# A change to a kernel

A Trainium2 kernel in raw Bass. Each change is traced through the code before it is run; then its result is given, and at the end why.

## The inputs

From the reference program:

~~~python
kernel_name = 'mk_gnn_resnorm_d2_gnn_r32_424d79'
~~~

The reference program's inputs, by name, type and shape:

~~~text
x: float32 [3125, 128]
src: int32 [100000]
dst: int32 [100000]
edge_type_9: int32 [100000]
L0_gnn_W_msg: float32 [128, 128]
L0_gnn_b_msg: float32 [128]
L0_gnn_edge_embed: float32 [9, 128]
L0_gnn_W_ih: float32 [384, 128]
L0_gnn_W_hh: float32 [384, 128]
L0_gnn_b_ih: float32 [384]
L0_gnn_b_hh: float32 [384]
L1_gnn_w_self1: float32 [128, 256]
L1_gnn_w_neigh1: float32 [128, 256]
L1_gnn_b1: float32 [256]
L1_gnn_w_self2: float32 [256, 128]
L1_gnn_w_neigh2: float32 [256, 128]
L1_gnn_b2: float32 [128]
~~~

## The kernel

This version passes the check below. Parts that the changes do not touch are left out, as marked.

~~~python
import concourse.bass as bass
from concourse import mybir
from contextlib import ExitStack
N, E, F, H2, NTYPE = 3125, 100000, 128, 256, 9
P = 128
TILES = -(-N // P)
LAST = N - (TILES - 1) * P
LASTW = 64
DW = (TILES - 1) * P + LASTW
CHUNKS = -(-E // P)
FULL = E // P
TAIL = E - FULL * P
U = 6
V = U // 2
SHARES = ((0, 1, 2), (3, 4, 5), (6, 7))
LEAST = len(SHARES)
BATCHES = -(-CHUNKS // U)
assert BATCHES + LEAST < 1 << 10 and LEAST * TILES < BATCHES
LAG = 3
DIVIDE = -(-(1 << 16) // U)
assert all(n * DIVIDE >> 16 == n // U for n in range(CHUNKS + U)) and (CHUNKS + U) * DIVIDE < 1 << 24
CP = CHUNKS + LEAST * U
assert (BATCHES + LEAST - 1) * U <= CP
DIGITS, GROUPS, BITS = 8, 3, 3
MAIN = GROUPS * P
assert DIGITS * BITS <= 24 and DIGITS * GROUPS == TILES - 1
SPAN = MAIN + (LAST + -LAST % 4)
TURNED = MAIN + P
WIDE = SPAN + NTYPE
ROW = WIDE + -WIDE % 4
RING = 4
PLANES = TURNED + (RING - 1) * MAIN
PAD_DST = 4000
CENTER = N // 2
NC = TILES // 4
PARTS = 3
CUTS = (0, 9, 18, TILES)
EARLY = 4
EARLY_BANKS = (2, 3, 5, 6)
EARLY_CUTS = (0, 7, 13, 19, TILES)
SCRATCH = 2048
def graph_kernel(nc, x, xT, dst_c, dst_t, src_c, src_t, typ_c, typ_t, wmsgT, bmsg, embed, wihT, whhT,
                 bgate, wself1, wneigh1, b1, wself2, wneigh2, b2, x1_dram, y_dram, res_dram, out):
    fp32, bf16, fp16 = mybir.dt.float32, mybir.dt.bfloat16, mybir.dt.float16
    i32, u32 = mybir.dt.int32, mybir.dt.uint32
    ALU, ACT, AX = mybir.AluOpType, mybir.ActivationFunctionType, mybir.AxisListType
    SIZE = {fp32: 4, i32: 4, u32: 4, bf16: 2, fp16: 2}
    ds = bass.ds
    ctx = ExitStack()
    top = [nc.sbuf_base + (-nc.sbuf_base) % 32]
    def nbytes(shape, dt):
        n = SIZE[dt]
        for s in shape[1:]:
            n *= s
        return n + (-n) % 32
    def place(region, name, shape, dt):
        t = nc.alloc_sbuf_tensor_at(name, shape, dt, offset=region[0])
        region[0] += nbytes(shape, dt)
        return t
    def region(size):
        at = top[0]
        top[0] += size + (-size) % 32
        return at
    def sb(name, shape, dt):
        return place(top, name, shape, dt)
    part_bytes = TILES * PARTS * F * 2
    AT_at = region(TILES * DW * 2)
    AT = place([AT_at], "AT", [P, TILES, DW], bf16)
    A_at, B_at, W_at = region(part_bytes), region(part_bytes), region(CP * NTYPE * 2 + TURNED * 4 + 64)
    D_again = AT[:, TILES - 1 - U:TILES - 1, (TILES - 2) * P:(TILES - 1) * P]
    r = [A_at]
    digits = place(r, "digits", [P, PLANES], i32)
    packedT = place(r, "packedT", [P, TURNED], i32)
    S = place(r, "S", [P, U, ROW], bf16)
    D = place(r, "D", [P, U, P], bf16)
    dst2 = place(r, "dst2", [P, CP, 2], fp16)
    assert r[0] <= A_at + part_bytes
    sums_at = A_at + part_bytes - 5 * 2048
    assert all(sums_at + 2048 * (q - 1) >= A_at + 4 * PARTS * F * 2 * q for q in range(1, 6))
    sums = [place([sums_at + 2048 * n], f"sums_{n + 1}", [P, 512], fp32) for n in range(5)]
    late_x = {n: place([at], f"x_{n}", [P, 512], fp32) for n, at in ((1, sums_at - 2048), (3, sums_at + 2048), (5, B_at))}
    r = [AT_at]
    raw_dst, raw_src, raw_typ = (place(r, n, [P, CP], i32) for n in ("raw_dst", "raw_src", "raw_typ"))
    last_i = place(r, "last_i", [TILES, CHUNKS], i32)
    src_high = place(r, "src_high", [P, CP], i32)
    src_low = place(r, "src_low", [P, CP], i32)
    src_digit = place(r, "src_digit", [P, CP], i32)
    typ_h = place(r, "typ_h", [P, CP], fp16)
    passed = place(r, "passed", [TILES, CHUNKS], bf16)
    bmsg_b, emb_s = (place(r, n, [NTYPE, F], fp32) for n in ("bmsg_b", "emb_s"))
# ... lines 91 to 94 left out
    T = place(r, "T", [P, NTYPE, CP], bf16)
    packed = place(r, "packed", [P, TURNED], fp32)
    x1p = place([A_at], "x1p", [P, TILES, PARTS, F], bf16)
    xp = place([B_at], "xp", [P, TILES, PARTS, F], bf16)
    slot = [place([W_at + 2048 * k], f"slot{k}", [P, 512], fp32) for k in range(8)]
    assert W_at + 8 * 2048 <= top[0]
    iota_at = top[0]
    iota_h = sb("iota_h", [P, SPAN], fp16)
    sums.append(place([iota_at], "sums_6", [P, LASTW], fp32))
    tile_off = sb("tile_off", [P, TILES + 1], fp32)
    iota_t = sb("iota_t", [P, 2, P], fp16)
    zero = sb("zero", [P, P], bf16)
    Cn = sb("Cn", [P, 4 * (NC + 1), NTYPE], fp32)
    c_stage = sb("c_stage", [P, 4, NTYPE], fp32)
    count = sb("count", [P, TILES, DIGITS], fp32)
    ident = sb("ident", [P, P], fp32)
    ones = sb("ones", [P, P], fp32)
    thr = sb("thr", [TILES, 1], fp32)
    tcol = sb("tcol", [TILES, 1], fp32)
    at_i = sb("at_i", [1, 32], i32)
    spans = sb("spans", [1, 32], fp32)
    plain = sb("plain", [1, 32], fp32)
    words = sb("words", [1, 32], fp32)
    extra = sb("extra", [1, 32], fp32)
    narrow = sb("narrow", [1, 8], fp32)
    entries = sb("entries", [1, 32], i32)
    verdict = sb("verdict", [P, 1], fp32)
    flag = sb("flag", [1, 4], fp32)
    flag_i = sb("flag_i", [1, 4], i32)
    ideg = sb("ideg", [P, TILES], fp32)
    Z_at = region(15 * F * 4)
# ... lines 126 to 161 left out
    with ctx:
        PS = ctx.enter_context(nc.psum_tensor("PS", [P, 8, 512], fp32))
        sems = {}
        def sem(name):
            if name not in sems:
                sems[name] = ctx.enter_context(nc.semaphore(name))
            return sems[name]
# ... lines 169 to 177 left out
        def tile_entry(eng, t):
            entry = eng.value_load(entries[0:1, ds(t, 1)], min_val=0, max_val=(1 << 20) - 1)
            first = (entry & 1023).with_bounds(min_val=0, max_val=BATCHES)
            more = (entry >> 10).with_bounds(min_val=2, max_val=BATCHES)
            return first, more
        def settle(eng, name):
            eng.sem_inc(sem(name), 1)
        def by_twos(q, start, end):
            return q.with_bounds(min_val=start, max_val=end - 2 + (end - start) % 2)
        def first_chunk(b):
            return (b * U).with_bounds(min_val=0, max_val=CP - U)
        def items_until(t, b, h):
            return b * U + t * (U - 1) + V * (h + 1)
        def is_general(eng):
            return eng.value_load(flag_i[0:1, 0:1], min_val=0, max_val=1)
        def general_rows(dve, v, general):
            def call(n):
                with dve.If(general):
                    if n == 0:
                        dve.wait_ge(sem("g_edges_in"), 96)
                        v.tensor_copy(g_dst[:, :], g_dst_i[:, :])
                        v.tensor_scalar(g_typ[:, :], g_typ_i[:, :], 0.0, float(NTYPE - 1), ALU.max, ALU.min).then_inc(sem("g_start"), 1)
                    else:
                        dve.wait_ge(sem("g_copied"), n)
                        v.memset(flag[:, 2:3], 0.0).then_inc(sem("g_start"), 1)
                    dve.wait_ge(sem("g_start"), n + 1)
                    with dve.Fori(0, CHUNKS) as c:
                        dve.wait_ge(sem("g_used"), c + n * CHUNKS)
                        v.tensor_scalar(g_onehot[:, :], g_iota[:, :], g_dst[:, ds(c, 1)], None, ALU.is_equal).then_inc(sem("g_onehot_set"), 1)
                        if n == 0:
                            v.tensor_scalar(g_rows[:, 0:NTYPE], g_iota[:, 0:NTYPE], g_typ[:, ds(c, 1)], None, ALU.is_equal).then_inc(sem("g_types_set"), 1)
                        else:
                            v.tensor_copy(g_idx[:, :], g_src[:, ds(c, 1)]).then_inc(sem("g_idx_set"), 1)
                with dve.Else():
                    dve.nop()
            return call
        def plane(f):
            at = f % RING
            return (TURNED + (at - 1) * MAIN if at else 0, MAIN if f else TURNED)
        def is_dense(t):
            return isinstance(t, int) and t < LAG
        def s_at(q):
            return sums[q - 1] if q else slot[0]
        def x_at(q):
            return late_x[q] if q % 2 else slot[2]
        def sizes(q):
            return (512, P, 4) if q < NC else (LASTW, LASTW, 1)
        block = ctx.enter_context(nc.Block())
        def is_general_after_flag(eng):
            eng.wait_ge(sem("flag_set"), 1)
            return is_general(eng)
        @block.sync
        def _(sp):
# ... lines 231 to 243 left out
            for to, of in matrices:
                sp.dma_start(to, of).then_inc(sem("matrices_in"), 16)
            general = is_general_after_flag(sp)
            with sp.If(general):
                sp.wait_ge(sem("g_pads_set"), 1)
                for ti, m, t in ((g_dst_i, dst_c, dst_t), (g_src, src_c, src_t), (g_typ_i, typ_c, typ_t)):
                    sp.dma_start(ti[:, 0:FULL], m).then_inc(sem("g_edges_in"), 16)
                    sp.dma_start(ti[0:TAIL, FULL:FULL + 1], t).then_inc(sem("g_edges_in"), 16)
            with sp.Else():
                sp.nop()
            def x_load(q):
                if q == 1:
                    sp.wait_ge(sem("digits_stored"), (TILES + 1) * DIGITS)
                elif q == 3:
                    sp.wait_ge(sem("p1_m_sum"), 3)
                elif q == 5:
                    sp.wait_ge(sem("late_out"), 2)
                elif q:
                    sp.wait_ge(sem("p1_y"), q - 1)
                cols = min(512, N - q * 512)
                sp.dma_start(x_at(q)[:, 0:cols], xT[:, q * 512:q * 512 + cols]).then_inc(sem(f"p1_xT_in{q % 2}"), 16)
            def x1_store(q):
                sp.wait_ge(sem("p1_x1"), q + 1)
                if q < NC:
                    sp.dma_start(x1_dram[q * 512:q * 512 + 512, :].rearrange("(t p) f -> p t f", p=P),
                                 slot[6][:, :].rearrange("p (t f) -> p t f", f=F)).then_inc(sem("p1_x1_out"), 16)
                else:
                    sp.dma_start(x1_dram[q * 512:q * 512 + LASTW, :], slot[6][0:LASTW, 0:F]).then_inc(sem("p1_x1_out"), 16)
# ... lines 272 to 278 left out
            def rows_dma(dram, sl, q, last, store, name):
                if last:
                    at, tile_rows = dram[ds(q * 512, LASTW), :], sl[0:LASTW, 0:F]
                else:
                    at = dram[ds(q * 512, 512), :].rearrange("(t p) f -> p t f", p=P)
                    tile_rows = sl[:, :].rearrange("p (t f) -> p t f", f=F)
                to, of = (at, tile_rows) if store else (tile_rows, at)
                sp.dma_start(to, of).then_inc(sem(name), 16)
            def pass2_store(q, last):
                sp.wait_ge(sem("p2_yf"), q + 1)
                rows_dma(y_dram, slot[4], q, last, True, "p2_y_out")
                sp.wait_ge(sem("p2_res"), q + 1)
                rows_dma(res_dram, slot[5], q, last, True, "p2_res_out")
# ... lines 292 to 303 left out
            def rows_in(q, par, last=False):
                if not isinstance(q, int) or q >= 2:
                    sp.wait_ge(sem("p3_sum"), 3 * (q - 1))
                rows_dma(res_dram, slot[par], q, last, False, f"p3_in{par}")
                rows_dma(x1_dram, slot[2 + par], q, last, False, f"p3_in{par}")
            def rows_out(q, par):
                sp.wait_ge(sem("p3_out"), q + 1)
                rows_dma(out, slot[6 + par], q, False, True, f"p3_stored{par}")
# ... lines 312 to 328 left out
        def _(pool):
# ... lines 330 to 345 left out
            def tile_iota(t, par):
                g.tensor_tensor(iota_t[:, par, :], iota_h[:, 0:P], tile_off[:, ds(t, 1)].to_broadcast([P, P]), ALU.add).then_inc(sem("iota_t_set"), 1)
            g.memset(packed[:, SPAN:], 0.0)
            g.memset(xp[:, TILES - 1, :, :], 0.0).then_inc(sem("xp_zeroed"), 1)
# ... lines 350 to 352 left out
            def type_columns(c0, half):
                where = half * V
                g.tensor_copy(S[:, where:where + V, SPAN:WIDE],
                              T[:, :, ds(c0 + where, V)].rearrange("p k c -> p c k")).then_inc(sem("types_placed"), 1)
            for half in range(2):
                type_columns(0, half)
# ... lines 359 to 385 left out
            def gather(call, table_dram):
                with pool.If(general):
                    with pool.Fori(0, CHUNKS) as c:
                        pool.wait_ge(sem("g_idx_set"), c + (call - 1) * CHUNKS + 1)
                        settle(pool, "pool_settled")
                        g.indirect_dma_start(g_rows[:, :], None, table_dram,
                                             bass.IndirectOffsetOnAxis(ap=g_idx[:, 0:1].bitcast(u32), axis=0)).then_inc(sem("g_rows_in"), 16)
                with pool.Else():
                    pool.nop()
            def low_parts(name, target, q, last):
                rows, k = (LASTW, 1) if last else (P, 4)
                full = slot[6 if name == "p1" else 4][0:rows, 0:k * F].rearrange("p (t f) -> p t f", f=F)
                rest = slot[0 if name == "p1" else 7][0:rows, 0:k * F].rearrange("p (t f) -> p t f", f=F)
                hi, mid, low = (target[0:rows, ds(4 * q, k), n, :] for n in range(PARTS))
                pool.wait_ge(sem(f"{name}_hi"), q + 1)
                g.tensor_tensor(rest, full, hi, ALU.subtract).then_inc(sem(f"{name}_rest"), 1)
                pool.wait_ge(sem(f"{name}_mid"), q + 1)
                g.tensor_tensor(low, rest, mid, ALU.subtract).then_inc(sem(f"{name}_low"), 1)
# ... lines 404 to 425 left out
        def _(dve):
            v = nc.vector
            chain = [0]
            def then(ins):
                chain[0] += 1
                ins.then_inc(sem("dve_chain"), 1)
                dve.wait_ge(sem("dve_chain"), chain[0])
            dve.wait_ge(sem("ends_in"), 16)
            dve.wait_ge(sem("consts"), 1)
            v.tensor_scalar(passed[:, 0:FULL], last_i[:, 0:FULL], thr[:, 0:1], None, ALU.is_lt, ALU.add,
                            accum_out=tcol[:, 0:1]).then_inc(sem("tile_columns"), 1)
            dve.wait_ge(sem("table_rows"), 1)
            then(v.tensor_scalar(at_i[:, 0:TILES], PS[0:1, 6, 0:TILES], float(CHUNKS - 1), float(DIVIDE), ALU.min, ALU.mult))
            then(v.tensor_scalar(at_i[:, 0:TILES], at_i[:, 0:TILES], 16, None, ALU.logical_shift_right))
            then(v.tensor_scalar(at_i[:, TILES:TILES + 1], at_i[:, TILES - 1:TILES], 2.0, float(BATCHES - 1), ALU.add, ALU.max))
            then(v.tensor_tensor(spans[:, 0:TILES], at_i[:, 1:TILES + 1], at_i[:, 0:TILES], ALU.subtract))
            v.tensor_reduce(narrow[:, 0:1], spans[:, 0:TILES], AX.X, ALU.min)
            then(v.scalar_tensor_tensor(out=words[:, 0:TILES], in0=spans[:, 0:TILES], scalar=1024.0, in1=at_i[:, 0:TILES], op0=ALU.mult, op1=ALU.add))
            v.tensor_tensor(extra[:, 0:TILES], words[:, 0:TILES], plain[:, 0:TILES], ALU.subtract)
# ... lines 445 to 448 left out
            dve.wait_ge(sem("src_in"), 32)
            v.tensor_scalar(src_high[:, :], raw_src[:, :], 10, 7, ALU.logical_shift_right, ALU.logical_shift_left)
            v.tensor_scalar(src_low[:, :], raw_src[:, :], P - 1, None, ALU.bitwise_and)
            then(v.tensor_scalar(src_digit[:, :], raw_src[:, :], 7, DIGITS - 1, ALU.logical_shift_right, ALU.bitwise_and))
            v.tensor_tensor(src_col[:, :], src_high[:, :], src_low[:, :], ALU.add)
            v.tensor_scalar(src_w[:, :].bitcast(i32), src_digit[:, :], float(BITS << 23), float(127 << 23), ALU.mult, ALU.add).then_inc(sem("keys_set"), 1)
            dve.wait_ge(sem("typ_in"), 32)
            then(v.tensor_scalar(typ_h[:, :], raw_typ[:, :], 0.0, float(NTYPE - 1), ALU.max, ALU.min))
            for k in range(NTYPE):
                ins = v.tensor_scalar(T[:, k, :], typ_h[:, :], float(k), None, ALU.is_equal)
            ins.then_inc(sem("edges_set"), 1)
            dve.wait_ge(sem("edges_set"), 1)
            def bias_sums():
                dve.wait_ge(sem("weights_in"), 16 * len(weights))
                v.tensor_tensor(rz_b[:, :], gate_b[:, 0:2], gate_b[:, 3:5], ALU.add)
                v.tensor_tensor(emb_b[:, :], emb_s[:, :], bmsg_b[:, :], ALU.add)
            def take_digits(t, some):
                dve.wait_ge(sem("packedT_in"), t + 1)
                for f in some:
                    dve.wait_ge(sem("digits_stored"), t * DIGITS + (f + 1 + DIGITS - RING))
                    at, n = plane(f)
                    v.tensor_scalar(digits[:, at:at + n], packedT[:, 0:n], BITS * f, (1 << BITS) - 1, ALU.logical_shift_right,
                                    ALU.bitwise_and).then_inc(sem("digits_taken"), 1)
            def dst_one_hots(ring, c0, h, par):
                half, chunks = slice(h * V, h * V + V), ds(c0 + h * V, V)
                v.tensor_tensor(ring[:, half, :].rearrange("p u (a b) -> p u a b", b=2),
                                iota_t[:, par, :].rearrange("p (a b) -> p a b", b=2).unsqueeze(1).to_broadcast([P, V, P // 2, 2]),
                                dst2[:, chunks, :].unsqueeze(2).to_broadcast([P, V, P // 2, 2]), ALU.is_equal).then_inc(sem("D_set"), 1)
            def src_one_hots(c0, h, helped=False):
                for u in range(h * V, h * V + V - (1 if helped and h else 0)):
                    v.tensor_scalar(S[:, u, 0:SPAN], iota_h[:, :], src_col[:, ds(c0 + u, 1)], src_w[:, ds(c0 + u, 1)],
                                    ALU.is_equal, ALU.mult).then_inc(sem("S_set"), 2 if helped and u == U - 2 else 1)
            def one_hots(t, b, par, helped, between_halves=lambda: None):
                c0 = first_chunk(b)
                for h in range(2):
                    if h == 1:
                        between_halves()
                    dve.wait_ge(sem("items_done"), items_until(t, b, h))
                    dst_one_hots(D, c0, h, par)
                    src_one_hots(c0, h, helped)
            def edge_rows(t, par, between):
                first, more = tile_entry(dve, t)
                dve.wait_ge(sem("iota_t_set"), t + 1)
                for h in range(2):
                    dst_one_hots(D_again, first_chunk(first), h, par)
                    if isinstance(t, int) and t == 0:
                        src_one_hots(0, h)
                between(0)
                with dve.Fori(1, more) as i:
                    one_hots(t, first + i, par, is_dense(t))
                between(1)
                one_hots(t, first + more, par, is_dense(t), lambda: between(2))
            def x_rest(c):
                dve.wait_ge(sem("x_hi"), c + 1)
                rows, k = (P, 4) if c < NC else (LAST, 1)
                staged = xstage[0:rows, 4 * c:4 * c + k, :]
                v.tensor_tensor(staged, staged, xp[0:rows, 4 * c:4 * c + k, 0, :], ALU.subtract).then_inc(sem("x_rest"), 1)
            def x_low(c):
                dve.wait_ge(sem("x_mid"), c + 1)
                rows, k = (P, 4) if c < NC else (LAST, 1)
                mid, low = (xp[0:rows, 4 * c:4 * c + k, n, :] for n in (1, 2))
                v.tensor_tensor(low, xstage[0:rows, 4 * c:4 * c + k, :], mid, ALU.subtract).then_inc(sem("x_split"), 1)
            def split_x(t, i):
                if t == 0 and i == 2:
                    bias_sums()
                for c in ((0, 1), (2, 3), (4, 5, NC))[i] if t else ():
                    (x_rest if t == 1 else x_low)(c)
            for t in range(LAG):
                edge_rows(t, t % 2, lambda i: split_x(t, i))
            with dve.Fori(LAG, TILES, 2) as t:
                t = by_twos(t, LAG, TILES)
                for n in range(2):
                    edge_rows(t + n, (LAG + n) % 2, lambda i: take_digits(t + n - LAG, SHARES[i]))
            def sum_out(q):
                dve.wait_ge(sem("early_agg"), q + 1)
                bank = EARLY_BANKS[q] if q < EARLY else 0
                v.tensor_copy(s_at(q)[:, :], PS[:, bank, :]).then_inc(sem("sums_out"), 1)
            take_digits(TILES - 3, range(DIGITS))
            dve.wait_ge(sem("tiles_summed"), TILES)
            for q in range(EARLY):
                sum_out(q)
            take_digits(TILES - 2, range(DIGITS))
            take_digits(TILES - 1, range(DIGITS))
            dve.wait_ge(sem("digits_stored"), (TILES + 1) * DIGITS)
            v.tensor_reduce(verdict[:, :], count[:, :, :], AX.XY, ALU.add).then_inc(sem("verdict_set"), 1)
            dve.wait_ge(sem("verdict_sum"), 1)
            then(v.tensor_scalar(flag[:, 0:1], PS[0:1, 7, 0:1], float(E), None, ALU.not_equal))
            v.tensor_copy(flag_i[:, 0:1], flag[:, 0:1]).then_inc(sem("flag_set"), 1)
            general = is_general_after_flag(dve)
            calls = general_rows(dve, v, general)
            calls(0)
            calls(1)
            dve.wait_ge(sem("types_ready"), 1)
            then(v.tensor_reduce(ideg[:, :], Cn[:, 0:TILES, :], AX.X, ALU.add))
            then(v.tensor_scalar(ideg[:, :], ideg[:, :], 1.0, None, ALU.max))
            then(v.reciprocal(ideg[:, :], ideg[:, :]))
            sum_out(EARLY)
            def inverse_degrees(q, w):
                if not isinstance(q, int) or q > 0:
                    dve.wait_ge(sem("p2_deg_sum"), q)
                    dve.wait_ge(sem("p2_low"), q - 1)
                for n in range(-(-w // P)):
                    ins = v.tensor_copy(slot[7][:, n * P:(n + 1) * P], ideg[:, ds(4 * q + n, 1)].to_broadcast([P, P]))
                ins.then_inc(sem("p2_deg_rows"), 1)
            def message_copy(q):
                w = sizes(q)[0]
                dve.wait_ge(sem("p1_m_sum"), q + 1)
                dve.wait_ge(sem("p1_gates"), q)
                v.tensor_copy(slot[1][:, 0:w], PS[:, 3, 0:w]).then_inc(sem("p1_m"), 1)
            def new_input(q):
                w = sizes(q)[0]
                rr, tt = slot[3][:, 0:w], slot[5][:, 0:w]
                dve.wait_ge(sem("p1_gates"), q + 1)
                dve.wait_ge(sem("p1_r"), q + 1)
                dve.wait_ge(sem("p1_y"), q)
                v.scalar_tensor_tensor(out=tt, in0=PS[:, 7, 0:w], scalar=gate_b[:, 5:6], in1=rr, op0=ALU.add, op1=ALU.mult).then_inc(sem("p1_t"), 1)
                dve.wait_ge(sem("p1_t"), 2 * q + 1)
                v.tensor_tensor(tt, tt, PS[:, 6, 0:w], ALU.add).then_inc(sem("p1_t"), 1)
# ... lines 567 to 576 left out
            def pass1_norm(q):
                _, rows, k = sizes(q)
                dve.wait_ge(sem("p1_yT"), q + 1)
                dve.wait_ge(sem("p1_x1_out"), 16 * q)
                dve.wait_ge(sem("p1_low"), q)
                norm("p1", q, rows, k, lambda n: PS[0:rows, 0, n * F:(n + 1) * F], slot[6], "p1_x1")
# ... lines 583 to 615 left out
            def mean_neighbours(q, w):
                nT = slot[0][:, 0:w]
                dve.wait_ge(sem("p2_deg_sum"), q + 1)
                v.tensor_copy(nT, PS[:, 5, 0:w]).then_inc(sem("p2_deg"), 1)
                dve.wait_ge(sem("p2_deg"), q + 1)
                dve.wait_ge(sem("p2_agg"), q + 1)
                v.tensor_tensor(nT, nT, PS[:, 1 if isinstance(q, int) and q == 0 else 0, 0:w], ALU.mult).then_inc(sem("p2_n"), 1)
            def residual(q, last):
                rows, k = (LASTW, 1) if last else (P, 4)
                dve.wait_ge(sem("p2_y_sum"), q + 1)
                dve.wait_ge(sem("p2_res_out"), 16 * q)
                v.tensor_tensor(slot[5][0:rows, 0:k * F].rearrange("p (t f) -> p t f", f=F),
                                PS[0:rows, 4, 0:k * F].rearrange("p (t f) -> p t f", f=F),
                                b2_b[0:rows, :].unsqueeze(1).to_broadcast([rows, k, F]), ALU.add).then_inc(sem("p2_res"), 1)
# ... lines 630 to 644 left out
            def pass3(q, par, last):
# ... lines 646 to 654 left out
                for n in range(k):
                    cols = slice(n * F, (n + 1) * F)
                    ins = v.scalar_tensor_tensor(out=total[:, cols], in0=total[:, cols], scalar=ideg[0:rows, ds(4 * q + n, 1)],
                                                 in1=slot[par][0:rows, cols], op0=ALU.mult, op1=ALU.add)
                ins.then_inc(sem("p3_sum"), 1)
# ... lines 660 to 662 left out
                dve.wait_ge(sem(f"p3_stored{par}"), (q - par) * 8)
                norm("p3", q, rows, k, lambda n: total[:, n * F:(n + 1) * F], slot[6 + par], "p3_out")
            with dve.Fori(0, NC, 2) as q:
                q = by_twos(q, 0, NC)
                pass3(q, 0, False)
                pass3(q + 1, 1, False)
            pass3(NC, 0, True)
        @block.tensor
        def _(pe):
            mm = nc.tensor.matmul
            pe.wait_ge(sem("consts"), 1)
            pe.wait_ge(sem("tile_columns"), 1)
            mm(PS[0:1, 6, 0:TILES], tcol[:, 0:1], ident[0:TILES, 0:TILES], start=True, stop=True).then_inc(sem("table_rows"), 1)
            mm(PS[:, 7, 0:16], zero[:, :], zero[:, 0:16], start=True, stop=True).then_inc(sem("items_done"), U)
            zeros = zero[:, 0:1].to_broadcast([P, 512])
            def early_sum(q, j0, j1):
                pe.wait_ge(sem("digits_stored"), (4 * q + 5) * DIGITS)
                if j0 == 0:
                    pe.wait_ge(sem("x_split"), NC + 1)
                bank = EARLY_BANKS[q] if q < EARLY else 0
                for j in range(j0, j1):
                    for s in range(PARTS):
                        ins = mm(PS[:, bank, :], xp[:, j, s, :], AT[:, j, q * 512:q * 512 + 512],
                                 start=(j == 0 and s == 0), stop=(j == TILES - 1 and s == PARTS - 1))
                if j1 == TILES:
                    ins.then_inc(sem("early_agg"), 1)
            def early_piece(t, n):
                q, r = divmod(t - LAG - 4, 4)
                if 0 <= q < EARLY:
                    j0, j1 = EARLY_CUTS[r:r + 2]
                    early_sum(q, j0 + (j1 - j0) * n // LEAST, j0 + (j1 - j0) * (n + 1) // LEAST)
            def turn_tile(t):
                pe.wait_ge(sem("packed_out"), t + 1)
                if not isinstance(t, int) or t > 0:
                    pe.wait_ge(sem("packedT_in"), t)
                for g in range(GROUPS + 1):
                    ins = nc.tensor.transpose(PS[:, 4, g * P:(g + 1) * P], packed[:, g * P:(g + 1) * P], ident[:, :])
                ins.then_inc(sem("turned"), 1)
            def count_tile(t, par):
                first, more = tile_entry(pe, t)
                if t >= 2:
                    pe.wait_ge(sem("packed_out"), t - 1)
                def one_pass(k, b, ring, helped, opens=False, closes=False, between_halves=lambda: None):
                    for u in range(U):
                        if u == V:
# ... lines 708 to 764 left out
            def agg_staged(name, q, w, bank=0):
                pe.wait_ge(sem(f"{name}_sum_staged"), q + 1)
                for n in range(-(-w // P)):
                    rows = min(P, w - n * P)
                    ins = nc.tensor.transpose(PS[:, bank, n * P:n * P + rows], g_stage[0:rows, n, :], ident[0:rows, 0:rows])
                ins.then_inc(sem(f"{name}_agg"), 1)
            def agg_share(name, parts, q, w, share):
                with pe.If(general):
                    if share == 2:
                        agg_staged(name, q, w)
                    else:
                        pe.nop()
                with pe.Else():
                    for j in range(CUTS[share], CUTS[share + 1]):
                        for s in range(PARTS):
                            ins = mm(PS[:, 0, 0:w], parts[:, j, s, :], AT[:, j, ds(q * 512, w)],
                                     start=(j == 0 and s == 0), stop=(j == TILES - 1 and s == PARTS - 1))
                    if share == 2:
                        ins.then_inc(sem(f"{name}_agg"), 1)
                pe.nop()
            def turn_types(name, q, w):
                pe.wait_ge(sem(f"{name}_types_staged"), q + 1)
                for n in range(-(-w // P)):
                    rows = min(P, w - n * P)
                    ins = nc.tensor.transpose(PS[0:NTYPE, 2, n * P:n * P + rows], c_stage[0:rows, n, :], ident[0:rows, 0:rows])
                ins.then_inc(sem(f"{name}_typeT"), 1)
            def messages(q):
                w = sizes(q)[0]
                if q >= 5:
                    pe.wait_ge(sem("late_out"), 2)
                if q:
                    pe.wait_ge(sem("p1_m"), q)
                mm(PS[:, 3, 0:w], wmsg_s[:, :], s_at(q)[:, 0:w], start=True, stop=False)
                pe.wait_ge(sem("p1_c"), q + 1)
                mm(PS[:, 3, 0:w], emb_b[:, :], slot[7][0:NTYPE, 0:w], start=False, stop=True).then_inc(sem("p1_m_sum"), 1)
# ... lines 800 to 812 left out
            def rows_back(q):
                w = sizes(q)[0]
                pe.wait_ge(sem("p1_y"), q + 1)
                pe.wait_ge(sem("p1_x1"), q)
                for n in range(-(-w // P)):
                    rows = min(P, w - n * P)
                    ins = nc.tensor.transpose(PS[0:rows, 0, n * P:(n + 1) * P], slot[4][:, n * P:n * P + rows], ident[:, :])
                ins.then_inc(sem("p1_yT"), 1)
            def late_sum(q, j0, j1):
                w = sizes(q)[0]
                if q == NC - 1 and j0 == 0:
                    pe.wait_ge(sem("late_out"), 1)
                with pe.If(general):
                    if j1 == TILES:
                        pe.sem_inc(sem("late_agg"), 1)
                    else:
                        pe.nop()
                with pe.Else():
                    for j in range(j0, j1):
                        for s in range(PARTS):
                            ins = mm(PS[:, 1, 0:w], xp[:, j, s, :], AT[:, j, q * 512:q * 512 + w],
                                     start=(j == 0 and s == 0), stop=(j == TILES - 1 and s == PARTS - 1))
                    if j1 == TILES:
                        ins.then_inc(sem("late_agg"), 1)
                pe.nop()
            def agg(name, parts, q, w, between):
                if not isinstance(q, int) or q > 1:
                    pe.wait_ge(sem("p2_n"), q)
                for share in range(3):
                    agg_share(name, parts, q, w, share)
                    between[share]()
            pe.wait_ge(sem("digits_stored"), (TILES + 1) * DIGITS)
            pe.wait_ge(sem("types_ready"), 1)
            pe.wait_ge(sem("sums_out"), EARLY + 1)
            with pe.If(general):
                for q in range(NC + 1):
                    w = sizes(q)[0]
                    if q >= 2:
                        pe.wait_ge(sem("g_filled"), q - 1)
                    for n in range(-(-w // P)):
                        rows = min(P, w - n * P)
                        ins = nc.tensor.transpose(PS[:, q % 2, n * P:n * P + rows], g_sum[0:rows, 4 * q + n, :], ident[0:rows, 0:rows])
                    ins.then_inc(sem("g_turned"), 1)
                pe.wait_ge(sem("g_filled"), NC + 1)
            with pe.Else():
                pe.nop()
            def p2_first(j0, j1):
                pe.wait_ge(sem("late_out"), 2)
                pe.wait_ge(sem("p1_low"), -(-j1 // 4))
                with pe.If(general):
                    pe.nop()
                with pe.Else():
                    for j in range(j0, j1):
                        for s in range(PARTS):
                            mm(PS[:, 1, :], x1p[:, j, s, :], AT[:, j, 0:512], start=(j == 0 and s == 0), stop=False)
                pe.nop()
            fills = {0: (lambda: late_sum(NC, 0, TILES), lambda: late_sum(NC - 1, 0, 4)),
                     1: (lambda: late_sum(NC - 1, 4, 9), lambda: late_sum(NC - 1, 9, 13)),
                     2: (lambda: late_sum(NC - 1, 13, 18), lambda: late_sum(NC - 1, 18, 22)),
# ... lines 872 to 874 left out
                     6: (lambda: p2_first(15, 18), lambda: p2_first(18, 20))}
            pe.wait_ge(sem("matrices_in"), 16 * len(matrices))
            turn_types("p1", 0, 512)
            messages(0)
# ... lines 879 to 903 left out
            def degrees(q, w):
                pe.wait_ge(sem("p2_deg_rows"), q + 1)
                if not isinstance(q, int) or q > 0:
                    pe.wait_ge(sem("p2_deg"), q)
                for n in range(-(-w // P)):
                    rows = min(P, w - n * P)
                    ins = nc.tensor.transpose(PS[:, 5, n * P:n * P + rows], slot[7][0:rows, n * P:(n + 1) * P], ident[0:rows, 0:rows])
                ins.then_inc(sem("p2_deg_sum"), 1)
            def hidden(q, w):
                pe.wait_ge(sem("p2_n"), q + 1)
                pe.wait_ge(sem("p2_x1c"), q + 1)
                pe.wait_ge(sem("p2_h"), 2 * q)
                for a in range(2):
                    mm(PS[:, 6 + a, 0:w], ws1[:, a, :], slot[3][:, 0:w], start=True, stop=False)
                    mm(PS[:, 6 + a, 0:w], wn1[:, a, :], slot[0][:, 0:w], start=False, stop=True).then_inc(sem("p2_h_sum"), 1)
# ... lines 919 to 940 left out
            def p2_step(q, w):
                def inputs():
                    hidden(q - 1, 512)
                    chunk_inputs(q, w)
                agg("p2", x1p, q, w, [inputs, lambda: degrees(q, w), lambda: second(q - 1, 512)])
# ... lines 946 to 969 left out
            def rows_staged(n, rows, q, par, done):
                mm(PS[0:rows, 4 * par + n, 0:F], ident[:, 0:rows], g_sum[:, ds(4 * q + n, 1), :].rearrange("p a f -> p (a f)"), start=True, stop=True)
                ins = mm(PS[0:rows, 4 * par + n, F:PARTS * F], zero[:, 0:rows], zero[:, 0:1].to_broadcast([P, (PARTS - 1) * F]), start=True, stop=True)
                if done:
                    ins.then_inc(sem("p3_agg"), 1)
# ... lines 975 to 991 left out
            with pe.Else():
                for n in range(4):
                    for j in range(begun, TILES):
                        ins = mm(PS[:, n, 0:PARTS * F], AT[:, j, n * P:n * P + P], xp[:, j, :, :].rearrange("p s f -> p (s f)"),
                                 start=False, stop=(j == TILES - 1))
                ins.then_inc(sem("p3_agg"), 1)
# ... lines 998 to 1002 left out
                agg_rows(q + 1, 1, False)
            agg_rows(NC, 0, True)
        @block.scalar
        def _(act):
            a = nc.scalar
            def packed_out(t, par):
                act.wait_ge(sem("tiles_summed"), t + 1)
                act.wait_ge(sem("turned"), t)
                a.activation(packed[:, 0:SPAN], PS[:, par, 0:SPAN], ACT.Copy)
                a.activation(Cn[:, ds(t, 1), :].rearrange("p a k -> p (a k)"), PS[:, par, SPAN:SPAN + NTYPE], ACT.Copy).then_inc(sem("packed_out"), 1)
            def packedT_in(t):
                act.wait_ge(sem("turned"), t + 1)
                act.wait_ge(sem("digits_taken"), t * DIGITS)
                a.activation(packedT[:, :], PS[:, 4, :], ACT.Copy).then_inc(sem("packedT_in"), 1)
            def store_digits(t, w, some=range(DIGITS)):
                for f in some:
                    act.wait_ge(sem("digits_taken"), t * DIGITS + f + 1)
                    at, n = plane(f)
                    a.activation(AT[:, f:f + n // P * DIGITS - DIGITS + 1:DIGITS, ds(t * P, w)],
                                 digits[:, at:at + n].rearrange("p (g m) -> p g m", m=P)[:, :, 0:w], ACT.Copy,
                                 accum_out=count[:, ds(t, 1), f:f + 1].rearrange("p a b -> p (a b)")).then_inc(sem("digits_stored"), 1)
            for c in range(NC + 1):
                rows, k = (P, 4) if c < NC else (LAST, 1)
                act.wait_ge(sem(f"x_in{c}"), 16)
                if c == NC:
                    act.wait_ge(sem("xp_zeroed"), 1)
                a.activation(xp[0:rows, 4 * c:4 * c + k, 0, :], xstage[0:rows, 4 * c:4 * c + k, :], ACT.Copy).then_inc(sem("x_hi"), 1)
            act.sem_inc(sem("digits_stored"), DIGITS)
            act.wait_ge(sem("keys_set"), 1)
            a.activation(src_wn[:, :], src_w[:, :], ACT.Copy, scale=-1.0).then_inc(sem("negated"), 1)
            act.wait_ge(sem("negated"), 1)
            act.wait_ge(sem("entries_set"), 1)
            def last_rows(t, b, done):
                c = first_chunk(b) + (U - 1)
                near = apart[:, ds(b & 1, 1), :].rearrange("p a s -> p (a s)")
                a.activation(near, iota_h[:, :], ACT.Abs, scale=-1.0, bias=src_col[:, ds(c, 1)]).then_inc(sem("apart_set"), 1)
                act.wait_ge(sem("apart_set"), done)
                act.wait_ge(sem("items_done"), items_until(t, b, 1))
                a.activation(S[:, U - 1, 0:SPAN], near, ACT.Relu, scale=src_wn[:, ds(c, 1)], bias=src_w[:, ds(c, 1)]).then_inc(sem("S_last_set"), 1)
            def x_mid(c):
                rows, k = (P, 4) if c < NC else (LAST, 1)
                act.wait_ge(sem("x_rest"), c + 1)
                a.activation(xp[0:rows, 4 * c:4 * c + k, 1, :], xstage[0:rows, 4 * c:4 * c + k, :], ACT.Copy).then_inc(sem("x_mid"), 1)
            def tile_steps(t, par):
                if not isinstance(t, int) or t >= LAG:
                    for share in SHARES:
                        store_digits(t - LAG, P, share)
                if not isinstance(t, int) or t >= 1:
                    packed_out(t - 1, par)
                if not isinstance(t, int) or t >= 2:
                    packedT_in(t - 2)
            for t in range(LAG):
                first, more = tile_entry(act, t)
                last_rows(t, first + 1, first + 1)
                tile_steps(t, (t - 1) % 2)
                if t == 2:
                    for c in range(NC + 1):
                        x_mid(c)
                with act.Fori(2, more + 1) as i:
                    last_rows(t, first + i, first + i)
            act.wait_ge(sem("x_split"), NC + 1)
            with act.Fori(LAG, TILES, 2) as t:
                t = by_twos(t, LAG, TILES)
                for n in range(2):
                    tile_steps(t + n, n)
            packed_out(TILES - 1, (TILES - 1) % 2)
            store_digits(TILES - 3, P)
            packedT_in(TILES - 2)
            store_digits(TILES - 2, P)
            packedT_in(TILES - 1)
            store_digits(TILES - 1, LASTW)
            general = is_general_after_flag(act)
            def general_out(n):
# ... lines 1076 to 1088 left out
            act.wait_ge(sem("packed_out"), TILES)
            a.activation(sd[:, 0:1], eps[:, :], ACT.Copy).then_inc(sem("types_ready"), 1)
            general_out(1)
            def sqrt_var(name, q, rows, k):
                act.wait_ge(sem(f"{name}_norm"), 3 * q + 2)
                a.activation(sd[0:rows, 0:k], meanvar[0:rows, 0:k, 1:2].rearrange("p t a -> p (t a)"), ACT.Sqrt, bias=eps[0:rows, :]).then_inc(sem(f"{name}_sd"), 1)
            def high_parts(name, target, full, rest, q, last):
                rows, k = (LASTW, 1) if last else (P, 4)
                if last:
                    act.wait_ge(sem("x1p_zeroed" if name == "p1" else "xp_zeroed"), 1)
                a.activation(target[0:rows, ds(4 * q, k), 0, :], full[0:rows, 0:k * F].rearrange("p (t f) -> p t f", f=F), ACT.Copy).then_inc(sem(f"{name}_hi"), 1)
                act.wait_ge(sem(f"{name}_rest"), q + 1)
                a.activation(target[0:rows, ds(4 * q, k), 1, :], rest[0:rows, 0:k * F].rearrange("p (t f) -> p t f", f=F), ACT.Copy).then_inc(sem(f"{name}_mid"), 1)
            def stage_types(name, q):
                a.activation(c_stage[:, :, :], Cn[:, ds(4 * q, 4), :], ACT.Copy).then_inc(sem(f"{name}_types_staged"), 1)
            def stage_sums(name, q):
                settle(act, "act_settled")
                with act.If(general):
                    a.activation(g_stage[:, :, :], g_sum[:, ds(4 * q, 4), :], ACT.Copy).then_inc(sem(f"{name}_sum_staged"), 1)
                with act.Else():
                    act.nop()
            def types_out(q):
                w = sizes(q)[0]
                act.wait_ge(sem("p1_typeT"), q + 1)
                act.wait_ge(sem("p1_m_sum"), q)
                a.activation(slot[7][0:NTYPE, 0:w], PS[0:NTYPE, 2, 0:w], ACT.Copy).then_inc(sem("p1_c"), 1)
            def late_out(n, q):
                w = sizes(q)[0]
                act.wait_ge(sem("late_agg"), n)
                act.wait_ge(sem("iota_t_set"), TILES + 1)
                with act.If(general):
                    act.sem_inc(sem("late_out"), 1)
                with act.Else():
                    a.activation(s_at(q)[:, 0:w], PS[:, 1, 0:w], ACT.Copy).then_inc(sem("late_out"), 1)
            def gate_functions(q):
                w = sizes(q)[0]
# ... lines 1125 to 1131 left out
            def normed(q):
                _, rows, k = sizes(q)
                sqrt_var("p1", q, rows, k)
                act.wait_ge(sem("p1_x1"), q + 1)
                high_parts("p1", x1p, slot[6], slot[0], q, q == NC)
            with act.If(general):
                for q in range(NC + 1):
                    w = sizes(q)[0]
                    act.wait_ge(sem("g_turned"), q + 1)
                    a.activation(s_at(q)[:, 0:w], PS[:, q % 2, 0:w], ACT.Copy).then_inc(sem("g_filled"), 1)
            with act.Else():
                act.nop()
# ... lines 1144 to 1163 left out
            def inputs_out(q, w):
                act.wait_ge(sem("p2_x1T"), q + 1)
                act.wait_ge(sem("p2_h_sum"), 2 * q)
                a.activation(slot[3][:, 0:w], PS[:, 2 if isinstance(q, int) and q == 0 else 1, 0:w], ACT.Copy).then_inc(sem("p2_x1c"), 1)
            def relu_rows(q, w):
                act.wait_ge(sem("p2_y_sum"), q)
                for n, sl in enumerate((slot[1], slot[6])):
                    act.wait_ge(sem("p2_h_sum"), 2 * q + n + 1)
                    a.activation(sl[:, 0:w], PS[:, 6 + n, 0:w], ACT.Relu, bias=b1_s[:, n:n + 1]).then_inc(sem("p2_h"), 1)
            def second_out(q, last):
                rows, k = (LASTW, 1) if last else (P, 4)
                act.wait_ge(sem("p2_y_sum"), q + 1)
                act.wait_ge(sem("p2_y_out"), 16 * q)
                act.wait_ge(sem("p2_low"), q)
                a.activation(slot[4][0:rows, 0:k * F], PS[0:rows, 3, 0:k * F], ACT.Copy).then_inc(sem("p2_yf"), 1)
                act.wait_ge(sem("p2_yf"), q + 1)
                high_parts("p2", xp, slot[4], slot[7], q, last)
# ... lines 1181 to 1198 left out
def kernel(**inputs):
# ... lines 1200 to 1216 left out
    args = [nc.dram_tensor(k, v.shape, mybir.dt.from_np(v.dtype), kind="ExternalInput").ap() for k, v in arrays.items()]
    fp32 = mybir.dt.float32
    scratch = [nc.dram_tensor(k, (DW, F), fp32, kind="Internal").ap() for k in ("x1_rows", "y_rows", "res_rows")]
    out = nc.dram_tensor("out_rows", (N, F), fp32, kind="ExternalOutput").ap()
# ... lines 1221 to 1223 left out
~~~

## The check

Each version is built for the chip and then run in the instruction-level simulator with its race detector on. The run must end, and the outputs must be finite and agree with the reference within bounds. A version can fail by a data race, a semaphore race, a deadlock, NaN or inf, wrong values, a read of memory that it has not written, or a refusal by the build. The simulator fills memory that was never written with NaN and refuses most reads of bytes that still belong to an earlier tile.

## Change 1, to the kernel above

~~~diff
--- before.py
+++ after.py
@@ -12,8 +12,7 @@
 TAIL = E - FULL * P
 U = 6
 V = U // 2
-SHARES = ((0, 1, 2), (3, 4, 5), (6, 7))
-LEAST = len(SHARES)
+LEAST = 3
 BATCHES = -(-CHUNKS // U)
 assert BATCHES + LEAST < 1 << 10 and LEAST * TILES < BATCHES
 LAG = 3
@@ -28,8 +27,12 @@
 TURNED = MAIN + P
 WIDE = SPAN + NTYPE
 ROW = WIDE + -WIDE % 4
-RING = 4
-PLANES = TURNED + (RING - 1) * MAIN
+WORDS = 3
+LANES = 3
+STORES = LANES + 1
+MASK = sum(((1 << BITS) - 1) << (BITS * WORDS * lane) for lane in range(LANES))
+assert WORDS * LANES >= DIGITS and BITS * WORDS * LANES <= 27 and MASK < 1 << 24
+assert all(8 * lane <= BITS * WORDS * lane and BITS * WORDS * lane + BITS <= 8 * lane + 8 for lane in range(LANES))
 PAD_DST = 4000
 CENTER = N // 2
 NC = TILES // 4
@@ -42,9 +45,9 @@
 def graph_kernel(nc, x, xT, dst_c, dst_t, src_c, src_t, typ_c, typ_t, wmsgT, bmsg, embed, wihT, whhT,
                  bgate, wself1, wneigh1, b1, wself2, wneigh2, b2, x1_dram, y_dram, res_dram, out):
     fp32, bf16, fp16 = mybir.dt.float32, mybir.dt.bfloat16, mybir.dt.float16
-    i32, u32 = mybir.dt.int32, mybir.dt.uint32
+    i32, u32, u8 = mybir.dt.int32, mybir.dt.uint32, mybir.dt.uint8
     ALU, ACT, AX = mybir.AluOpType, mybir.ActivationFunctionType, mybir.AxisListType
-    SIZE = {fp32: 4, i32: 4, u32: 4, bf16: 2, fp16: 2}
+    SIZE = {u8: 1, fp32: 4, i32: 4, u32: 4, bf16: 2, fp16: 2}
     ds = bass.ds
     ctx = ExitStack()
     top = [nc.sbuf_base + (-nc.sbuf_base) % 32]
@@ -69,7 +72,7 @@
     A_at, B_at, W_at = region(part_bytes), region(part_bytes), region(CP * NTYPE * 2 + TURNED * 4 + 64)
     D_again = AT[:, TILES - 1 - U:TILES - 1, (TILES - 2) * P:(TILES - 1) * P]
     r = [A_at]
-    digits = place(r, "digits", [P, PLANES], i32)
+    digits = place(r, "digits", [P, WORDS, TURNED], i32)
     packedT = place(r, "packedT", [P, TURNED], i32)
     S = place(r, "S", [P, U, ROW], bf16)
     D = place(r, "D", [P, U, P], bf16)
@@ -106,7 +109,7 @@
     zero = sb("zero", [P, P], bf16)
     Cn = sb("Cn", [P, 4 * (NC + 1), NTYPE], fp32)
     c_stage = sb("c_stage", [P, 4, NTYPE], fp32)
-    count = sb("count", [P, TILES, DIGITS], fp32)
+    count = sb("count", [P, TILES, STORES], fp32)
     ident = sb("ident", [P, P], fp32)
     ones = sb("ones", [P, P], fp32)
     thr = sb("thr", [TILES, 1], fp32)
@@ -211,9 +214,6 @@
                 with dve.Else():
                     dve.nop()
             return call
-        def plane(f):
-            at = f % RING
-            return (TURNED + (at - 1) * MAIN if at else 0, MAIN if f else TURNED)
         def is_dense(t):
             return isinstance(t, int) and t < LAG
         def s_at(q):
@@ -253,7 +253,7 @@
                 sp.nop()
             def x_load(q):
                 if q == 1:
-                    sp.wait_ge(sem("digits_stored"), (TILES + 1) * DIGITS)
+                    sp.wait_ge(sem("digits_stored"), (TILES + 1) * STORES)
                 elif q == 3:
                     sp.wait_ge(sem("p1_m_sum"), 3)
                 elif q == 5:
@@ -462,12 +462,12 @@
                 dve.wait_ge(sem("weights_in"), 16 * len(weights))
                 v.tensor_tensor(rz_b[:, :], gate_b[:, 0:2], gate_b[:, 3:5], ALU.add)
                 v.tensor_tensor(emb_b[:, :], emb_s[:, :], bmsg_b[:, :], ALU.add)
-            def take_digits(t, some):
+            def take_digits(t):
                 dve.wait_ge(sem("packedT_in"), t + 1)
-                for f in some:
-                    dve.wait_ge(sem("digits_stored"), t * DIGITS + (f + 1 + DIGITS - RING))
-                    at, n = plane(f)
-                    v.tensor_scalar(digits[:, at:at + n], packedT[:, 0:n], BITS * f, (1 << BITS) - 1, ALU.logical_shift_right,
+                dve.wait_ge(sem("digits_stored"), t * STORES + STORES)
+                for word in range(WORDS):
+                    n = MAIN if word else TURNED
+                    v.tensor_scalar(digits[:, word, 0:n], packedT[:, 0:n], BITS * word, MASK, ALU.logical_shift_right,
                                     ALU.bitwise_and).then_inc(sem("digits_taken"), 1)
             def dst_one_hots(ring, c0, h, par):
                 half, chunks = slice(h * V, h * V + V), ds(c0 + h * V, V)
@@ -518,18 +518,18 @@
             with dve.Fori(LAG, TILES, 2) as t:
                 t = by_twos(t, LAG, TILES)
                 for n in range(2):
-                    edge_rows(t + n, (LAG + n) % 2, lambda i: take_digits(t + n - LAG, SHARES[i]))
+                    edge_rows(t + n, (LAG + n) % 2, lambda i: i or take_digits(t + n - LAG))
             def sum_out(q):
                 dve.wait_ge(sem("early_agg"), q + 1)
                 bank = EARLY_BANKS[q] if q < EARLY else 0
                 v.tensor_copy(s_at(q)[:, :], PS[:, bank, :]).then_inc(sem("sums_out"), 1)
-            take_digits(TILES - 3, range(DIGITS))
+            take_digits(TILES - 3)
             dve.wait_ge(sem("tiles_summed"), TILES)
             for q in range(EARLY):
                 sum_out(q)
-            take_digits(TILES - 2, range(DIGITS))
-            take_digits(TILES - 1, range(DIGITS))
-            dve.wait_ge(sem("digits_stored"), (TILES + 1) * DIGITS)
+            take_digits(TILES - 2)
+            take_digits(TILES - 1)
+            dve.wait_ge(sem("digits_stored"), (TILES + 1) * STORES)
             v.tensor_reduce(verdict[:, :], count[:, :, :], AX.XY, ALU.add).then_inc(sem("verdict_set"), 1)
             dve.wait_ge(sem("verdict_sum"), 1)
             then(v.tensor_scalar(flag[:, 0:1], PS[0:1, 7, 0:1], float(E), None, ALU.not_equal))
@@ -676,7 +676,7 @@
             mm(PS[:, 7, 0:16], zero[:, :], zero[:, 0:16], start=True, stop=True).then_inc(sem("items_done"), U)
             zeros = zero[:, 0:1].to_broadcast([P, 512])
             def early_sum(q, j0, j1):
-                pe.wait_ge(sem("digits_stored"), (4 * q + 5) * DIGITS)
+                pe.wait_ge(sem("digits_stored"), (4 * q + 5) * STORES)
                 if j0 == 0:
                     pe.wait_ge(sem("x_split"), NC + 1)
                 bank = EARLY_BANKS[q] if q < EARLY else 0
@@ -841,7 +841,7 @@
                 for share in range(3):
                     agg_share(name, parts, q, w, share)
                     between[share]()
-            pe.wait_ge(sem("digits_stored"), (TILES + 1) * DIGITS)
+            pe.wait_ge(sem("digits_stored"), (TILES + 1) * STORES)
             pe.wait_ge(sem("types_ready"), 1)
             pe.wait_ge(sem("sums_out"), EARLY + 1)
             with pe.If(general):
@@ -1012,22 +1012,25 @@
                 a.activation(Cn[:, ds(t, 1), :].rearrange("p a k -> p (a k)"), PS[:, par, SPAN:SPAN + NTYPE], ACT.Copy).then_inc(sem("packed_out"), 1)
             def packedT_in(t):
                 act.wait_ge(sem("turned"), t + 1)
-                act.wait_ge(sem("digits_taken"), t * DIGITS)
+                act.wait_ge(sem("digits_taken"), t * WORDS)
                 a.activation(packedT[:, :], PS[:, 4, :], ACT.Copy).then_inc(sem("packedT_in"), 1)
-            def store_digits(t, w, some=range(DIGITS)):
-                for f in some:
-                    act.wait_ge(sem("digits_taken"), t * DIGITS + f + 1)
-                    at, n = plane(f)
-                    a.activation(AT[:, f:f + n // P * DIGITS - DIGITS + 1:DIGITS, ds(t * P, w)],
-                                 digits[:, at:at + n].rearrange("p (g m) -> p g m", m=P)[:, :, 0:w], ACT.Copy,
-                                 accum_out=count[:, ds(t, 1), f:f + 1].rearrange("p a b -> p (a b)")).then_inc(sem("digits_stored"), 1)
+            def store_digits(t, w):
+                digit_bytes = digits[:, :, :].bitcast(u8).rearrange("p f (g m k) -> p f g m k", m=P, k=4)
+                for lane in range(LANES):
+                    n = min(WORDS, DIGITS - WORDS * lane)
+                    act.wait_ge(sem("digits_taken"), t * WORDS + n)
+                    a.activation(AT[:, 0:TILES - 1, ds(t * P, w)].rearrange("p (g f) m -> p f g m", f=DIGITS)[:, WORDS * lane:WORDS * lane + n, :, :],
+                                 digit_bytes[:, 0:n, 0:GROUPS, 0:w, lane], ACT.Copy, scale=2.0 ** (8 * lane - BITS * WORDS * lane),
+                                 accum_out=count[:, ds(t, 1), lane:lane + 1].rearrange("p a b -> p (a b)")).then_inc(sem("digits_stored"), 1)
+                a.activation(AT[:, TILES - 1, ds(t * P, w)], digit_bytes[:, 0, GROUPS, 0:w, 0], ACT.Copy,
+                             accum_out=count[:, ds(t, 1), LANES:LANES + 1].rearrange("p a b -> p (a b)")).then_inc(sem("digits_stored"), 1)
             for c in range(NC + 1):
                 rows, k = (P, 4) if c < NC else (LAST, 1)
                 act.wait_ge(sem(f"x_in{c}"), 16)
                 if c == NC:
                     act.wait_ge(sem("xp_zeroed"), 1)
                 a.activation(xp[0:rows, 4 * c:4 * c + k, 0, :], xstage[0:rows, 4 * c:4 * c + k, :], ACT.Copy).then_inc(sem("x_hi"), 1)
-            act.sem_inc(sem("digits_stored"), DIGITS)
+            act.sem_inc(sem("digits_stored"), STORES)
             act.wait_ge(sem("keys_set"), 1)
             a.activation(src_wn[:, :], src_w[:, :], ACT.Copy, scale=-1.0).then_inc(sem("negated"), 1)
             act.wait_ge(sem("negated"), 1)
@@ -1045,8 +1048,7 @@
                 a.activation(xp[0:rows, 4 * c:4 * c + k, 1, :], xstage[0:rows, 4 * c:4 * c + k, :], ACT.Copy).then_inc(sem("x_mid"), 1)
             def tile_steps(t, par):
                 if not isinstance(t, int) or t >= LAG:
-                    for share in SHARES:
-                        store_digits(t - LAG, P, share)
+                    store_digits(t - LAG, P)
                 if not isinstance(t, int) or t >= 1:
                     packed_out(t - 1, par)
                 if not isinstance(t, int) or t >= 2:
~~~

### Trace

1. The hunks in the diff's order:
- Constants: `SHARES` goes and `LEAST = 3` stays. `RING`/`PLANES` go. `WORDS = 3`, `LANES = 3`, `STORES = 4` and `MASK` come in with asserts.
- `u8` is added as a dtype.
- `digits` becomes `[P, 3, 512]` i32, which shifts `packedT`, `S`, `D` and `dst2` in region A.
- `count` becomes `[P, 25, 4]`. `plane` is removed.
- `x_load(1)`, DVE's final wait, `early_sum` and PE's late wait count `digits_stored` in fours.
- `take_digits` does three masked shifts per tile and, inside `edge_rows`, runs only at `between(0)`.
- `packedT_in` counts `digits_taken` in threes.
- `store_digits` does three lane stores from a byte view plus one tail store. The initial `sem_inc` is 4.
- `tile_steps` calls `store_digits` once.

2. Constants. N = 3125 gives TILES = 25, LAST = 53, MAIN = 384, SPAN = 384 + 56 = 440, TURNED = 512, DW = 3136. MASK = 7 + 7·512 + 7·262144 = 1838599, below 2^24. The asserts read 9 ≥ 8, 27 ≤ 27, and lane bits 0..2 in byte 0, 9..11 in byte 1, 18..20 in byte 2. All hold.

3. Does each byte give the right digit? Word w is `packedT >> 3w` masked, so lane l holds bits 9l+3w and up, which is digit f = 3l + w. Lane 1 reads byte 1 and sees 2·digit; its scale is 2^(8−9) = 0.5. Lane 2 reads byte 2 and sees 4·digit; its scale is 2^(16−18) = 0.25. Lane 0 has scale 1. Lane 2 takes `n = min(3, 8 - 6)` = 2 words, digits 6 and 7. All eight digits are covered once, and every value is exact in bf16.

4. Is the destination tile right? `src_digit` is (src>>7)&7 and the column group is src>>10, so the source tile is 8g + f. The target `"p (g f) m -> p f g m"` with f = 8, sliced at 3l, names tiles 8g + 3l + w. The source `digit_bytes[:, 0:n, 0:GROUPS, 0:w, lane]` has dims word, group, m, in the same order. Tile 24 is group 3, digit 0, and the fourth store reads `digit_bytes[:, 0, GROUPS, 0:w, 0]`, which matches.

5. Are the operands legal? The u8 view of `[P,3,512]` i32 is `[P,3,2048]`, and g·m·k = 4·128·4 = 2048. Source steps are 2048, 512 and 4 bytes. Destination steps are 3136, 25088 and 1 elements, under the 32768 that overflows the 16-bit step field. Three free dims fit the 4-D operand layout the Trainium skill gives for SBUF, and partitions come from dim 0 alone. A 1-byte operand may start anywhere. Both sides are [P, n, 3, w] with n 3 or 2. ACTIVATE with an immediate scale applies it before the function. The Trainium skill does not list ScalarE's input dtypes, so uint8 there is a residual doubt.

6. Is the mask exact as an immediate? Shift and AND on an i32 stream run in raw-bit mode, the mode of the former mask 7. The new mask is an integer that fp32 also represents exactly. `packedT` comes from values meant to stay below 2^24. If a digit overflows into bit 24, word 2 lane 2 would hold it, but that word is not stored in lane 2, so the count falls short of E as before.

7. Unwritten bytes. Words 1 and 2 write only columns 0..383. Lane stores read groups 0..2, columns 0..383; group 3 is read from word 0 only, which has n = TURNED. Nothing unwritten is read.

8. `count`. The four accumulator outputs per tile fill columns 0..3 for t = 0..24, and the accumulator sums scaled results, so digits and not 2× or 4× digits. The `AX.XY` reduction covers exactly 100 written columns and totals E.

9. Space and aliases in region A. part_bytes = 19200. `digits` takes 6144 and `packedT` ends at 8192. `S` is 6·452·2 = 5424, padded to 5440, ending at 13632. `D` ends at 15168. CHUNKS = 782 and CP = 782 + 18 = 800, so `dst2` takes 3200 and ends at 18368. The assert holds. `sums_at` is 8960, above `packedT`'s end. Does `sum_out(1)`, before `take_digits(23)`, hit live bytes? It writes 8960..11008 inside `S`, behind `wait_ge(sem("tiles_summed"), TILES)`. `late_x[1]` at 6912..8960 overlaps `packedT`, and its load waits for 26·4 = 104 stores, after every take.

10. `digits` is now single-buffered: can take t overwrite words still being stored? `digits_stored` starts at 4. Take 0 waits for 4. Take 1 waits for 8, all of tile 0's stores. Take 10 waits for 44, which is 4 + 10·4. Take 24 waits for 100 = 4 + 24·4. Each overwrite follows all four reads.

11. Stores after takes: lane 0 waits for 3t + 3, all three words; lanes 1 and 2 wait for 3t + 3 and 3t + 2, already met. The tail store has no wait of its own, but it follows these waits on ACT. Only DVE increments `digits_taken`. `packedT_in(t)` waits for 3t, every take of t−1, before rewriting `packedT`.

12. Does moving everything to `between(0)` close a cycle? At DVE tile 3, take 0 needs `packedT_in` 1, made by ACT's `tile_steps(2)`, and 4 stored, made by the `sem_inc`. At tile 10, take 7 needs `packedT_in(7)`, which is in `tile_steps(9)` behind `store_digits(6)`; so the 32 stores it wants come no later than a wait the old first share had already. `store_digits(6)` needs take 6 from DVE tile 9, earlier. At tile 24, take 21 is analogous. `lambda i: i or take_digits(...)` calls at 0 and returns 1 or 2 otherwise, so each tile is taken once.

13. End: ACT runs `packed_out(24)`, store 22, in 23, store 23, in 24, store 24. DVE takes 22, then waits for `tiles_summed` 25, drains sums, takes 23 and 24. Take 22 needs `packedT_in(22)` from `tile_steps(24)`. Take 23 needs store 22, whose take is done. No cycle shows.

14. `D_again` aliases `AT` columns of tile 23. Could store 23 land while PE reads it? Take 23 follows the `tiles_summed` wait on DVE, and store 23 waits for that take.

15. PE: `early_sum(q)` waits for (4q+5)·4. For q = 0 that is 20 = 4 + 4·4, tiles 0..3 stored. At t = 7 tile 3 was taken in DVE's tile 6, so this is met. q = 4 wants 84, tiles 0..19. The late PE wait, `x_load(1)` and DVE's final wait want 104 = 4 + 25·4, reached exactly.

16. The rest of `count_tile` and `one_pass`, and lines 126 to 161, are left out. Every printed use of `DIGITS` as a semaphore multiple was converted, and the remaining printed uses describe layout.

17. Weighing: neither a fault of order nor one of value appears. The riskiest new access is ACT's strided byte read of the single-buffered `digits`; `dve.wait_ge(sem("digits_stored"), t * STORES + STORES)` closes it against overwrite, and `act.wait_ge(sem("digits_taken"), t * WORDS + n)` against an early read. The remaining risk is the builder's view of a uint8, three-free-dim ACTIVATE. The forecast is a pass.

Verdict before the run: it passes the check (chance of passing: 86 in 100).

### Result

The version passed the check. It also gave the right result on a Trainium2 chip.

## Why change 1 passed

A near version read memory that it had not written, or went out of bounds:

~~~text
RuntimeError: Attempt to read data for sbuf tensor digit_bytes_50 (id: 7) accessed memory that's potentially conflicting with
  - digits_51 (line 60, 
~~~

From that version to this one:

~~~diff
--- before.py
+++ after.py
@@ -73,5 +73,4 @@
     D_again = AT[:, TILES - 1 - U:TILES - 1, (TILES - 2) * P:(TILES - 1) * P]
     r = [A_at]
-    digit_bytes = place([r[0]], "digit_bytes", [P, WORDS, GROUPS + 1, P, 4], u8)
     digits = place(r, "digits", [P, WORDS, TURNED], i32)
     packedT = place(r, "packedT", [P, TURNED], i32)
@@ -1017,4 +1016,5 @@
                 a.activation(packedT[:, :], PS[:, 4, :], ACT.Copy).then_inc(sem("packedT_in"), 1)
             def store_digits(t, w):
+                digit_bytes = digits[:, :, :].bitcast(u8).rearrange("p f (g m k) -> p f g m k", m=P, k=4)
                 for lane in range(LANES):
                     n = min(WORDS, DIGITS - WORDS * lane)
~~~

The easiest place to break is the byte read of integer words. DVE writes `digits[:, word, 0:n]` as int32, and ACT reads single bytes of the same 6144 bytes per partition. In the passing version the read goes through `digits[:, :, :].bitcast(u8).rearrange(...)`, a view of the same tensor, so the bytes read belong to the tensor that was written.

The near version instead placed a second tensor, `digit_bytes`, at `[r[0]]`, and then `digits` at the same offset. Its shape `[P, WORDS, GROUPS + 1, P, 4]` covers the same 3·4·128·4 = 6144 bytes in the same order. The message refuses reading `digit_bytes_50` because the memory conflicts with `digits_51`. The rule comes from the check and the message: most reads of bytes that belong to another tensor are refused, this one included, even when offset and layout agree. How the near version would behave on a chip was not run.

Order is kept by two waits: `t * STORES + STORES` before a take overwrites `digits`, and `t * WORDS + n` before a store reads it. The values hold because masked lanes 0, 1 and 2 carry 1, 2 and 4 times the digit, and the scales 1, 0.5 and 0.25 undo that.

The trace in hindsight. The forecast was right. Steps 3, 4, 10 and 11 decide it: lane arithmetic, destination tiles and the two waits. Recounted: mask 1838599, 6144 bytes of `digits`, region A end 18368, take 24 at 100 stores, final count 104. Step 5 uses the byte view but never asks under which tensor's name the bytes are read, the point on which the near version failed. The result settles step 5's "residual doubt" about uint8 as ScalarE input with three free dims: the build took it and the chip gave the right result. Step 16 names the left-out parts of `count_tile` and `one_pass` and rests nothing on them.

To carry over. When a change reads a buffer at another dtype, check that the read is a bitcast view of the tensor that was written and not a second tensor placed at the same offset, then check the lane arithmetic and the waits in both directions.
